# A change to a kernel

A Trainium2 kernel in raw Bass. Each change is traced through the code before it is run; then its result is given, and at the end why.

## The inputs

From the reference program:

~~~python
kernel_name = 'mk_gnn_preln_d4_gnn_r16_f88f90'
~~~

The reference program's inputs, by name, type and shape:

~~~text
x: float32 [6250, 128]
src: int32 [206250]
dst: int32 [206250]
edge_weight: float32 [206250]
L0_gnn_W1: float32 [128, 128]
L0_gnn_b1: float32 [128]
L0_gnn_W2: float32 [128, 128]
L0_gnn_b2: float32 [128]
L1_gnn_Wl: float32 [128, 128]
L1_gnn_bl: float32 [128]
L1_gnn_Wr: float32 [128, 128]
L1_gnn_gn_weight: float32 [128]
L1_gnn_gn_bias: float32 [128]
L1_gnn_mean_scale: float32 [128]
L2_gnn_x_clique: float32 [3125, 128]
L2_gnn_W: float32 [128, 128]
L2_gnn_b: float32 [128]
L3_gnn_W_in: float32 [128, 128]
L3_gnn_b_in: float32 [128]
L3_gnn_W_msg: float32 [128, 128]
L3_gnn_W_ih: float32 [384, 128]
L3_gnn_b_ih: float32 [384]
L3_gnn_W_hh: float32 [384, 128]
L3_gnn_b_hh: float32 [384]
L3_gnn_W_out: float32 [128, 128]
L3_gnn_b_out: float32 [128]
~~~

## The kernel

This version passes the check below. Parts that the changes do not touch are left out, as marked.

~~~python
from contextlib import ExitStack
import concourse.bass as bass
from concourse import mybir
F32 = mybir.dt.float32
F16 = mybir.dt.float16
BF16 = mybir.dt.bfloat16
I32 = mybir.dt.int32
ALU = mybir.AluOpType
ACT = mybir.ActivationFunctionType
AX_X = mybir.AxisListType.X
AX_XY = mybir.AxisListType.XY
P = 128
# ... lines 13 to 25 left out
TILE = 512
# ... lines 27 to 37 left out
SUBS = 7
SHS = NB // SUBS
# ... lines 40 to 48 left out
DEG_BLOCKS = -(-NQUAD * 2 // P)
# ... lines 50 to 52 left out
N_PIECES = NBLK * SUBS
# ... lines 54 to 69 left out
def build_gnn(nc, A, out):
    with ExitStack() as ctx:
# ... lines 72 to 74 left out
        def sem(name):
            if name not in sems:
                sems[name] = ctx.enter_context(nc.semaphore(name))
            return sems[name]
# ... lines 79 to 82 left out
        cells_dram = nc.dram_tensor("edge_counts", (NBLK, SUBS, P, NSUB * PART), F16).ap()
# ... lines 84 to 130 left out
        piece = big.view(0, 2 * NPAD, F16).rearrange("p (s k q n d) -> p s k q n d", s=2, k=SUBS, q=NSUB, n=SHS)
# ... lines 132 to 170 left out
        reach = hs[:].rearrange("p b d -> p (b d)")[0:DEG_BLOCKS, 4 * P:7 * P].rearrange("p (j c) -> p j c", j=3)
# ... lines 172 to 234 left out
        ps = ctx.enter_context(nc.psum_tensor("ps", [P, 8 * TILE], F32))
# ... lines 236 to 241 left out
        p_reach = [ps[0:DEG_BLOCKS, j * TILE:j * TILE + P] for j in range(3)]
# ... lines 243 to 273 left out
        PIECE_CREDIT = 2 * SUBS
# ... lines 275 to 283 left out
        def _(sp):
# ... lines 285 to 339 left out
            def store_half(h, b, par):
                sp.wait_ge(sem("count_taken"), h * SGS + SGS + 2)
                sp.dma_start(cells_dram[bass.ds(b, 1), :, :, par * PART:(par + 1) * PART].rearrange("o k p n -> p (o k) n"),
                             store_slot[:, par, :, :].rearrange("p (k n) d -> p k (n d)", k=SUBS)).then_inc(
# ... lines 344 to 385 left out
            def load_cliques(b, first=False):
                if not first:
                    sp.wait_ge(sem("xc_split"), b + 1)
# ... lines 389 to 396 left out
            def count_sorted():
# ... lines 398 to 428 left out
                for k in range(SUBS):
# ... lines 430 to 441 left out
            def load_pieces(l):
                def load_block(b, par, cliques, width=NSUB, loaded=False):
                    if l == 1:
                        sp.wait_ge(sem("taken"), b + 1)
# ... lines 446 to 449 left out
                    for k in () if loaded else range(SUBS):
                        sp.wait_ge(sem("piece_used"), b * SUBS + used_base(l) + k + 1)
                        sp.sem_inc(sem("passed"), 1)
                        if l == 1:
                            sp.wait_ge(sem("piece_counted"), b * SUBS + k + 1)
                            sp.sem_inc(sem("passed"), 1)
                            sp.wait_ge(sem("piece_counted_act"), b * SUBS + k + 1)
                        load_piece(b, par, k, width)
                    if cliques:
# ... lines 459 to 599 left out
        def _(pe):
# ... lines 601 to 699 left out
            def count_sorted():
# ... lines 701 to 717 left out
                for j in range(3):
                    for t in range(DEG_BLOCKS):
                        n = min(P, TAB - t * P)
                        last = mm(p_reach[j][:, 0:n], pick_row[:, DEG_BLOCKS - 1 - t:2 * DEG_BLOCKS - 1 - t],
# ... lines 722 to 731 left out
            def multiply(l):
                def flip(n, k, par):
                    for c in range(2):
                        pe.wait_ge(sem("flip_copied"), n * 2 + c + 1)
# ... lines 736 to 739 left out
                def mix(n, odd, b, par):
                    pe.wait_ge(sem("flip_copied"), n * 2 + 4)
                    pe.sem_inc(sem("passed"), 1)
                    pe.wait_ge(sem("xc_split"), b + 2)
                    pe.sem_inc(sem("passed"), 1)
                    pe.wait_ge(sem("mix_added"), n + 1)
# ... lines 746 to 751 left out
                def multiply_block(b, par, i, cliques, first=False, width=NSUB):
                    pe.wait_ge(sem("taken"), b + layer_base(l) * (NBLK + 2) + 1)
                    for k in range(SUBS):
                        n = b * SUBS + k
                        pe.sem_inc(sem("passed"), 1)
                        pe.wait_ge(sem(f"piece{par}_{k}"), piece_count(l, par, i))
                        if cliques:
# ... lines 759 to 766 left out
                        if cliques and not (first and k == 0):
# ... lines 768 to 771 left out
                def f():
                    pe.sem_inc(sem("piece_used"), PIECE_CREDIT)
                    cliques = l == 1
                    if cliques:
                        pe.sem_inc(sem("mixed"), 2)
                    pe.wait_ge(sem(f"planes_ready{l}"), NB if l == 1 else NS)
                    multiply_block(0, 0, 0, cliques, first=True)
                    with pe.Fori(0, L2B // 2) as i:
                        multiply_block(i * 2 + 1, 1, i, cliques)
                        multiply_block(i * 2 + 2, 0, i + 1, cliques)
                    if cliques:
                        mix(L2B * SUBS - 1, 0, L2B - 1, 0)
# ... lines 784 to 910 left out
            output(NS - 1)
        @block.scalar
        def _(act):
            def ln_std(i):
                act.wait_ge(sem("ln_var"), i + 2 + NB)
                nc.scalar.activation(rstd[:], rstd[:], ACT.Sqrt).then_inc(sem("ln_std"), 1)
            def stage_agg(i):
                nc.scalar.copy(agg_s[:], sum1[:, bass.ds(i * W, W)]).then_inc(sem("agg_staged"), 1)
            def from_tab(write, tab, first, last, side):
                full = NQUAD // NGT
                over = min(last, NQUAD - full * NGT) - first
                if over > 0:
                    write(tab[:, full * NGT * 2:].rearrange("p (g s) -> p g s", s=2)[:, first:first + over, :],
                          p_tab[side][:, 0:over, :, full])
                t = tab[:, 0:full * NGT * 2].rearrange("p (n g s) -> p g s n", g=NGT, s=2)[:, first:last]
                return write(t, p_tab[side][:, 0:last - first, :, 0:full])
            act.wait_ge(sem("scan_ready"), 1)
            for g in SIGNED:
                nc.scalar.activation(junk[:, 0:NCH], dmax_f, ACT.Sign, bias=sign_base[:, g:g + 1], scale=-1.0,
                                     accum_out=sign_sum[:, g:g + 1]).then_inc(sem("signs"), 1)
                act.drain()
            act.wait_ge(sem("w_rows"), 1)
            nc.scalar.copy(rec_rows[0:RP, :, 2], p_rows).then_inc(sem("rec_filled"), 1)
            act.wait_ge(sem("src_split"), 1)
            nc.scalar.copy(rec_rows[0:RP, :, 1], src_rows_i[0:RP, :]).then_inc(sem("rec_filled"), 1)
            act.wait_ge(sem("starts_in"), 16)
            nc.scalar.copy(dmin_f, dmin_i).then_inc(sem("starts_cast"), 1)
            def high_parts(n, first, last):
                act.wait_ge(sem(f"rec_in{n}"), 32 * (last - first))
                nc.scalar.copy(lo16[:, first:last], rec[:, first:last, :, 0:P, 1]).then_inc(sem("lo_made"), 1)
                nc.scalar.activation(whi16[:, first:last], rec[:, first:last, :, 0:P, 2], ACT.Copy,
                                     scale=w_scale[:]).then_inc(sem("whi_made"), 1)
            act.wait_ge(sem("order_seen"), 1)
            nc.scalar.activation(junk[0:RP, 0:RW * (P - 1)], scr[0:RP, 0:RW * (P - 1)], ACT.Copy,
                                 accum_out=bad4[0:RP, 0:1]).then_inc(sem("order_summed"), 1)
            act.drain()
            act.wait_ge(sem("order_seen"), 2)
            nc.scalar.activation(junk[:, 0:NCH - 1], dmin_f[:, 1:NCH], ACT.Copy,
                                 accum_out=bad4[:, 1:2]).then_inc(sem("order_summed"), 1)
            act.wait_ge(sem("ln_var"), 1)
            nc.scalar.activation(rstd0, rstd0, ACT.Sqrt).then_inc(sem("ln_std"), 1)
            act.wait_ge(sem("w_scale_ready"), 1)
            high_parts(0, *TILES[0])
            act.wait_ge(sem("ln_scaled"), 1)
            for b in range(ACT_ROWS):
                last = nc.scalar.activation(h0[:, b, :], h0[:, b, :], ACT.Relu, bias=shift0[:, b:b + 1],
                                            scale=rstd0[:, b:b + 1])
            last.then_inc(sem("h0_ready"), 1)
            high_parts(1, *TILES[1])
            for n, (first, last) in enumerate(TILES):
                for step, tab in ((0, LO), (2, WHI)):
                    act.wait_ge(sem("flipped"), n * 4 + step + 1)
                    from_tab(lambda t, v: nc.scalar.copy(t, v), tabs[tab], first, last, 0).then_inc(sem("tab_taken0"), 1)
            act.wait_ge(sem("order_known"), 1)
            order = act.value_load(any_order[0:1, 0:1], min_val=0, max_val=1)
            def take_supergroup(h, par, i, s):
                if s == 0:
                    act.wait_ge(sem(f"half_saved{par}"), i * 16 + 16)
                    act.sem_inc(sem("passed"), 1)
                act.wait_ge(sem("count_ready"), h * SGS + s + 1)
                cols = slice(s * SG, (s + 1) * SG)
                nc.scalar.copy(store_slot[:, par, :, cols], p_count[s % 2]).then_inc(sem("count_taken"), 1)
                if s == 0:
                    act.wait_ge(sem("weighed"), h + 1)
                    act.sem_inc(sem("passed"), 1)
                act.wait_ge(sem("weight_ready"), h * SGS + s + 1 + 2 * RING)
                nc.scalar.copy(w32[:, par, :, cols], p_weight[s % 4]).then_inc(sem("weight_taken"), 1)
            def row_std(g):
                act.wait_ge(sem("ln_var"), g + 2)
                nc.scalar.activation(rstd[:, 0:1], rstd[:, 0:1], ACT.Sqrt).then_inc(sem("ln_std"), 1)
            def take_sum(h, par):
                act.wait_ge(sem("lin1"), h + 1)
                act.sem_inc(sem("passed"), 1)
                act.wait_ge(sem("weighed"), h + 3)
                nc.scalar.activation(sum_s[par], p_sum, ACT.Copy, scale=w_unit[:]).then_inc(sem("sum_taken"), 1)
            def take_half(h, par, i, summed=True, normed=True):
                for s in range(SGS):
                    take_supergroup(h, par, i, s)
                    if s == 0 and summed:
                        take_sum(h - 2, par)
# ... lines 991 to 996 stand in the diff
                take_half(1, 1, 0, False, False)
                take_half(2, 0, 1, True, False)
                with act.Fori(1, NHALF // 2) as i:
                    take_half(i * 2 + 1, 1, i)
                    take_half(i * 2 + 2, 0, i + 1)
                take_sum(NB - 2, 1)
                row_std(NB - 3)
                take_sum(NB - 1, 0)
                act.drain()
                act.sem_inc(sem("agg_done"), 1)
                row_std(NB - 2)
                row_std(NB - 1)
            def rows_any():
                def step(g, par):
                    act.wait_ge(sem("lin1"), g + 1)
                    act.sem_inc(sem("passed"), 1)
                    nc.scalar.activation(sum_s[par], agg[:, bass.ds(g * P, P)], ACT.Copy).then_inc(sem("sum_taken"), 1)
                    row_std(g)
                act.wait_ge(sem("agg_done"), 1)
                with act.Fori(0, NB // 2) as i:
                    step(i * 2, 0)
                    step(i * 2 + 1, 1)
                step(NB - 1, 0)
            def idle():
                act.sem_inc(sem("passed"), 1)
            def count_pieces():
                def copy_flip(n, c, odd, par):
                    act.wait_ge(sem("flips"), n * 2 + c + 1)
                    act.sem_inc(sem("passed"), 1)
                    if c == 0:
                        act.wait_ge(sem("mixed"), n + 1)
                    nc.scalar.activation(flipped[:, odd, c, :], p_flip[c], ACT.Copy, scale=xc_unit[:, par, c:c + 1]).then_inc(
                        sem("flip_copied"), 1)
                def count_block(b, par, i, cliques, width=NSUB):
                    for k in range(SUBS):
                        if cliques:
                            if k == 0:
                                act.wait_ge(sem("xc_split"), b + 2)
                                act.sem_inc(sem("passed"), 1)
                            copy_flip(b * SUBS + k, 0, (par + k) % 2, par)
                            copy_flip(b * SUBS + k, 1, (par + k) % 2, par)
                        if k == 0:
                            act.wait_ge(sem("part_added"), b + 1)
                            act.sem_inc(sem("passed"), 1)
                        act.wait_ge(sem(f"piece{par}_{k}"), piece_count(1, par, i))
                        for j in range(KD, SHS):
                            sh = k * SHS + j
                            last = nc.scalar.activation(unused[:, j, 0:width, :], piece[:, par, k, 0:width, j, :], ACT.Copy,
# ... lines 1045 to 1053 stand in the diff
                    count_block(i * 2 + 2, 0, i + 1, True)
                with act.Fori(L2B // 2, NBLK // 2 - 1) as i:
                    count_block(i * 2 + 1, 1, i, False)
                    count_block(i * 2 + 2, 0, i + 1, False)
                count_block(NBLK - 2, 1, NBLK // 2 - 1, False)
                count_block(NBLK - 1, 0, NBLK // 2, False, NSUB // 2)
            act.sem_inc(sem("sum_taken"), 1)
            branch(act, order, rows_any, count_sorted)
            branch(act, order, idle, count_pieces)
            def gelu(i):
                act.wait_ge(sem("biased"), i + 2)
                nc.scalar.activation(f_all[:, bass.ds(i * SB, SB), :], blocks(r_s), ACT.Gelu).then_inc(sem("gelu"), 1)
            act.wait_ge(sem("agg_done"), 2)
            stage_agg(0)
            with act.Fori(0, NS - 1) as i:
                act.wait_ge(sem("lin2"), i + 1)
                stage_agg(i + 1)
                gelu(i)
            gelu(NS - 1)
            with act.Fori(0, NS) as i:
                act.wait_ge(sem("centred"), i + 1)
                nc.scalar.activation(sq_all[:, bass.ds(i * SB, SB), :], f_all[:, bass.ds(i * SB, SB), :],
                                     ACT.Square).then_inc(sem("squared"), 1)
            act.wait_ge(sem("var_ready"), 1)
            nc.scalar.activation(gain[:], gain[:], ACT.Sqrt).then_inc(sem("std_ready"), 1)
            def stage_cliques(i):
                act.wait_ge(sem("lin3"), i + 1)
                nc.scalar.copy(agg_s[:], steps_of(clique_sum, i)).then_inc(sem("agg_staged"), 1)
                act.wait_ge(sem("x_new"), i + 1)
                act.sem_inc(sem("passed"), 1)
                for b in range(SB):
                    last = nc.scalar.activation(r_s[:, b * D:(b + 1) * D], clique_out[:], ACT.Copy,
                                                scale=last_share[:, bass.ds(i * SB + b, 1)])
                last.then_inc(sem("beyond"), 1)
            act.wait_ge(sem("gain_ready"), 1)
            stage_cliques(0)
            with act.Fori(0, NS - 1) as i:
                stage_cliques(i + 1)
                ln_std(i)
            ln_std(NS - 1)
            act.wait_ge(sem("agg_done"), 3)
            act.wait_ge(sem("area_free3"), 1)
            b_in_gate = b_gates["b_ih"][:, 2:3]
            def copy_rows(i):
                act.wait_ge(sem("hT"), i + NS + 1)
                nc.scalar.copy(hT_s[:], pA[:, 0:W]).then_inc(sem("hT_s"), 1)
            def copy_messages(i):
                act.wait_ge(sem("hidden"), i + 1)
                nc.scalar.activation(steps_of(hid2, i % 2), pB[:, 0:W], ACT.Identity, bias=b_in[:]).then_inc(
                    sem("hidden_s"), 1)
                act.wait_ge(sem("hid_sum"), i + 1)
                nc.scalar.copy(ah_s, pC[:, 0:W]).then_inc(sem("hid_sum_s"), 1)
                act.wait_ge(sem("msg_sum"), i + 1)
                nc.scalar.copy(am_s, pD[:, 0:W]).then_inc(sem("msg_sum_s"), 1)
            def sigmoids(i):
                act.wait_ge(sem("r_gate"), i + 1)
                nc.scalar.activation(r_s, pA[:, 0:W], ACT.Sigmoid, bias=b_rz[:, 0:1]).then_inc(sem("r_ready"), 1)
                act.wait_ge(sem("z_gate"), i + 1)
                nc.scalar.activation(z_s, pB[:, 0:W], ACT.Sigmoid, bias=b_rz[:, 1:2]).then_inc(sem("z_ready"), 1)
            def tanh(i):
                act.wait_ge(sem("n_in"), i + 2)
                nc.scalar.activation(n_s, t_s, ACT.Tanh, bias=b_in_gate).then_inc(sem("tanh"), 1)
            copy_rows(0)
            copy_messages(0)
            with act.Fori(0, NS - 1) as i:
                sigmoids(i)
                copy_rows(i + 1)
                tanh(i)
                copy_messages(i + 1)
            sigmoids(NS - 1)
            tanh(NS - 1)
        @block.vector
        def _(dve):
            V = nc.vector
            dve.wait_ge(sem("made"), 6)
            V.tensor_copy(gbase[:], gbase_i[:])
            V.tensor_copy(iota16[:], iota_i)
            V.tensor_copy(lo_pair[:], iota_i[:, 0:P].rearrange("p (n o) -> p n o", o=1).to_broadcast([P, P, 2]))
            V.tensor_copy(cell_pair[:], cell_iota_i.rearrange("p (n o) -> p n o", o=1).to_broadcast([P, CELLS, 2]))
            V.tensor_copy(tile_off[:], tile_off_i[:])
# ... lines 1134 to 1398 left out
            def row_rstd(g):
                dve.wait_ge(sem("ln_std"), g + 2)
                V.reciprocal(rstd[:, 0:1], rstd[:, 0:1])
            def row_norm(par):
                V.tensor_scalar(norm_one, x_row[par], mv[:, 0, 0:1], rstd[:, 0:1], ALU.subtract, ALU.mult).then_inc(
                    sem("x1_read"), 1)
            def halves_of(g):
                return (planes1[:, bass.ds(g, 1), n, :].rearrange("p o n -> p (o n)") for n in range(2))
            def row_relu(g, par):
                dve.wait_ge(sem("h1_out"), g * 16 + 16)
                V.tensor_scalar(new_row[par], norm_one, 0.0, None, ALU.max).then_inc(sem("h1_new"), 1)
                hi, _ = halves_of(g)
                V.tensor_scalar(hi, norm_one, 0.0, SCALE, ALU.max, ALU.mult)
            def row_rest(g, par):
                hi, lo = halves_of(g)
                V.scalar_tensor_tensor(out=lo, in0=new_row[par], scalar=SCALE, in1=hi, op0=ALU.mult,
                                       op1=ALU.subtract).then_inc(sem("planes_ready1"), 1)
            def half_onehots(h, par, summed=True, last=True, oldest=True, first=False):
                for j in range(DUOS):
                    make_onehots(h * DUOS + j, j % RING)
                    if not (first and j == 0):
                        weigh_onehots(h * DUOS + j - 1, (j - 1) % RING)
                    if oldest:
                        if j == 0:
                            row_norm(par)
                        if j == 1:
                            row_relu(h - 4, par)
                        if j == 2:
                            row_rest(h - 4, par)
                    if last:
                        if j == 0:
                            add_bias1(h - 3)
                        if j == 1:
                            leaky()
                        if j == 2:
                            add_x(h - 3, 1 - par)
                        if j == 3:
                            row_stats(1 - par)
                        if j == 4:
                            row_mean()
                        if j == 5:
                            row_var()
                        if j == 7:
                            row_rstd(h - 3)
                    if summed and j == 6:
                        prod1(h - 2, par)
                    dve.drain()
            def row_sum(g, par):
                add_bias1(g)
                dve.drain()
                leaky()
                dve.drain()
                add_x(g, par)
                dve.drain()
                row_stats(par)
                dve.drain()
                row_mean()
                dve.drain()
                row_var()
            def row_planes(g, par):
                row_norm(par)
                dve.drain()
                row_relu(g, par)
                dve.drain()
                row_rest(g, par)
            def row_end(g, par):
                row_rstd(g)
                dve.drain()
                row_planes(g, par)
            def rows_any():
                def step(g, par):
                    prod1(g, par)
                    row_sum(g, par)
                    row_end(g, par)
                    dve.drain()
                with dve.Fori(0, NB // 2) as i:
                    step(i * 2, 0)
                    step(i * 2 + 1, 1)
                step(NB - 1, 0)
                dve.drain()
# ... lines 1479 to 1484 stand in the diff
                half_onehots(3, 1, True, True, False)
                half_onehots(4, 0)
                with dve.Fori(2, NHALF // 2) as i:
                    half_onehots(i * 2 + 1, 1)
                    half_onehots(i * 2 + 2, 0)
                weigh_onehots(NDUO - 1, RING - 1)
                dve.drain()
                for j in range(3):
                    V.tensor_scalar(tabs[LO + j], tabs[KEY], 64.0 * j + 1.0, None, ALU.is_ge)
                V.memset(pick_row[:], 0.0)
                dve.drain()
                V.memset(pick_row[:, DEG_BLOCKS - 1:DEG_BLOCKS], 1.0).then_inc(sem("bad_known"), 1)
                row_planes(NB - 4, 1)
                row_sum(NB - 3, 0)
                prod1(NB - 2, 1)
                row_end(NB - 3, 0)
                row_sum(NB - 2, 1)
                prod1(NB - 1, 0)
                row_end(NB - 2, 1)
                row_sum(NB - 1, 0)
# ... lines 1505 to 1511 stand in the diff
                dve.drain()
                V.tensor_scalar(inv_deg_g, deg_g, 1.0, None, ALU.max)
                dve.drain()
                V.reciprocal(inv_deg_g, inv_deg_g).then_inc(sem("deg_counted"), 1)
                dve.wait_ge(sem("agg_done"), 1)
            def split_cliques(b, par):
                rows = xc_in.rearrange("p (c d) -> p c d", c=2)
                unit = xc_unit[:, par, :]
                dve.wait_ge(sem("xc_loaded"), b * 16 + 16)
                V.tensor_reduce(xc_top, rows, AX_X, ALU.max, apply_absolute_value=True)
                dve.drain()
                V.tensor_scalar(xc_top, xc_top, 1e-30, None, ALU.max)
                dve.drain()
                V.tensor_scalar(unit.bitcast(I32), xc_top.bitcast(I32), 0x7f800000, None, ALU.bitwise_and)
                dve.drain()
                V.reciprocal(xc_inv, unit)
                dve.drain()
                for c in range(2):
                    V.tensor_scalar(xc_plane[:, par, c, 0, :], rows[:, c, :], xc_inv[:, c:c + 1], None, ALU.mult)
                dve.drain()
                for c in range(2):
                    last = V.scalar_tensor_tensor(out=xc_plane[:, par, c, 1, :], in0=rows[:, c, :], scalar=xc_inv[:, c:c + 1],
                                                  in1=xc_plane[:, par, c, 0, :], op0=ALU.mult, op1=ALU.subtract)
                last.then_inc(sem("xc_split"), 1)
            def multiply(l):
                def add_mix(n, k, first=False):
                    dve.wait_ge(sem("mixed"), n + 3)
                    cols = clique_sum[:, k * W:(k + 1) * W]
                    if first:
                        V.tensor_copy(cols, p_mix).then_inc(sem("mix_added"), 1)
                    else:
                        V.tensor_tensor(cols, cols, p_mix, ALU.add).then_inc(sem("mix_added"), 1)
                def take_block(b, par, i, which, cliques, first=False, width=NSUB):
                    if cliques:
                        split_cliques(b, par)
                    if l == 1:
                        for k in range(SUBS):
                            dve.wait_ge(sem(f"piece{par}_{k}"), piece_count(1, par, i))
                            V.tensor_reduce(out_part[:, par, k * SHS:k * SHS + KD],
                                            piece[:, par, k, 0:width, 0:KD, :].rearrange("p q n d -> p n q d"), AX_XY,
                                            ALU.add).then_inc(sem("piece_counted"), 1)
                            if cliques and not (first and k == 0):
                                add_mix(b * SUBS + k - 1, (k + SUBS - 1) % SUBS, first)
                        dve.drain()
                        dve.wait_ge(sem("piece_counted_act"), b * SUBS + 3 * SUBS)
                        V.tensor_tensor(out_cnt[:, which, :], out_cnt[:, which, :], out_part[:, par, :], ALU.add).then_inc(
                            sem("part_added"), 1)
                        dve.drain()
                        dve.wait_ge(sem(f"deg_in{par}"), i * 16 + 16)
                        dve.sem_inc(sem("passed"), 1)
                    n = width * SUBD
                    dve.wait_ge(sem("piece_used"), b * SUBS + used_base(l) + PIECE_CREDIT + SUBS)
                    sums, cols = ps[:, par * TILE:par * TILE + n], (sum1 if l == 1 else agg)[:, bass.ds(b * TD, n)]
                    if l == 1:
                        V.scalar_tensor_tensor(out=cols, in0=sums, scalar=1.0 / SCALE,
                                               in1=inv_deg_s[:, par * TD:par * TD + n], op0=ALU.mult,
                                               op1=ALU.mult).then_inc(sem("taken"), 1)
# ... lines 1569 to 1582 stand in the diff
                        take_block(i * 2 + 1, 1, i, 0, cliques)
                        take_block(i * 2 + 2, 0, i + 1, 0, cliques)
                    if cliques:
                        add_mix(L2B * SUBS - 1, SUBS - 1)
                    with dve.Fori(L2B // 2, NBLK // 2 - 1) as i:
                        take_block(i * 2 + 1, 1, i, 1, False)
                        take_block(i * 2 + 2, 0, i + 1, 1, False)
                    take_block(NBLK - 2, 1, NBLK // 2 - 1, 1, False)
                    take_block(NBLK - 1, 0, NBLK // 2, 1, False, width=NSUB // 2)
                    dve.drain()
                    if cliques:
                        V.tensor_tensor(inv_cnt[:], out_cnt[:, 0, :], out_cnt[:, 1, :], ALU.add)
                        dve.drain()
                        V.tensor_scalar(inv_cnt[:], inv_cnt[:], 1.0, None, ALU.max)
                        dve.drain()
                        V.reciprocal(inv_cnt[:], inv_cnt[:])
                        dve.drain()
                    dve.sem_inc(sem("agg_done"), 1)
                return f
            dve.wait_ge(sem("consts_in"), 16 * N_CONST_LOADS)
            dve.wait_ge(sem("b12_spread"), 1)
            V.tensor_copy(bias1[:], p_lin)
            dve.drain()
            dve.sem_inc(sem("lin1_read"), 1)
            branch(dve, order, both(sum_any(0), rows_any), count_sorted)
            V.tensor_copy(last_clique[:], last_col[:].to_broadcast([P, P]))
            branch(dve, order, both(sum_any(CLIQUES), sum_any(LAYER_1)), multiply(1))
            def over_blocks(t):
                return t[:].rearrange("p (o d) -> p o d", o=1).to_broadcast([P, SB, D])
            def add_bias(i, first=False):
                dve.wait_ge(sem("lin2"), i + 1)
                if not first:
                    dve.wait_ge(sem("gelu"), i)
                V.tensor_tensor(blocks(r_s), blocks(pB[:, 0:W]), over_blocks(bcast["bl"]), ALU.add).then_inc(
                    sem("biased"), 1)
            def copy_rows(i):
                dve.wait_ge(sem("hT"), i + 1)
                V.tensor_copy(hT_s[:], pA[:, 0:W]).then_inc(sem("hT_s"), 1)
            copy_rows(0)
            dve.wait_ge(sem("lin2"), 1)
            copy_rows(1)
            add_bias(0, True)
            with dve.Fori(1, NS - 1) as i:
                dve.wait_ge(sem("lin2"), i + 1)
                copy_rows(i + 1)
                add_bias(i)
            add_bias(NS - 1)
            dve.wait_ge(sem("mean_sum"), 1)
            V.scalar_tensor_tensor(out=scaled_mean[:], in0=pC[:, 0:D], scalar=1.0 / N_NODES, in1=bcast["mean_scale"][:],
                                   op0=ALU.mult, op1=ALU.mult)
            dve.drain()
            with dve.Fori(0, NS) as i:
                f = f_all[:, bass.ds(i * SB, SB), :]
                V.tensor_tensor(f, f, over_blocks(scaled_mean), ALU.subtract).then_inc(sem("centred"), 1)
            V.tensor_tensor(shift[:], bcast["gn_bias"][:], bcast["bc"][:], ALU.add)
            V.tensor_tensor(last_share[:], out_cnt[:, 1, :], inv_cnt[:], ALU.mult)
            dve.wait_ge(sem("clique_lin"), 1)
            V.tensor_copy(clique_out[:], pA[:, 0:D])
            V.tensor_scalar(gain[:], pC[:, 0:D], 1.0 / N_NODES, EPS, ALU.mult, ALU.add).then_inc(sem("var_ready"), 1)
            dve.wait_ge(sem("std_ready"), 1)
            V.reciprocal(scaled_mean[:], gain[:])
            dve.drain()
            V.tensor_tensor(gain[:], scaled_mean[:], bcast["gn_weight"][:], ALU.mult)
            dve.drain()
            dve.sem_inc(sem("gain_ready"), 1)
            dve.sem_inc(sem("x_new"), 1)
            x2 = row_slots[2]
            with dve.Fori(0, NS) as i:
                rows_seen(i)
                dve.wait_ge(sem("lin3"), i + 2)
                dve.wait_ge(sem("beyond"), i + 1)
                n3 = blocks(n_s)
                for b in range(SB):
                    V.scalar_tensor_tensor(out=n3[:, b, :], in0=blocks(pB[:, 0:W])[:, b, :],
                                           scalar=inv_cnt[:, bass.ds(i * SB + b, 1)], in1=blocks(r_s)[:, b, :],
                                           op0=ALU.mult, op1=ALU.add)
                dve.drain()
                dve.wait_ge(sem("norm_rows"), i + 1)
                V.tensor_tensor(n_s, n_s, z_s, ALU.add)
                dve.drain()
# ... lines 1663 to 1729 left out
~~~

## The check

Each version is built for the chip and then run in the instruction-level simulator with its race detector on. The run must end, and the outputs must be finite and agree with the reference within bounds. A version can fail by a data race, a semaphore race, a deadlock, NaN or inf, wrong values, a read of memory that it has not written, or a refusal by the build. The simulator fills memory that was never written with NaN and refuses most reads of bytes that still belong to an earlier tile.

## Change 1, to the kernel above

~~~diff
--- before.py
+++ after.py
@@ -991,6 +991,9 @@
                     if s == 9 and normed:
                         row_std(h - 3)
             def count_sorted():
+                act.sem_inc(sem("piece_counted_act"), 2 * SUBS)
+                act.sem_inc(sem("part_added"), 2)
+                act.sem_inc(sem("flip_copied"), 2)
                 act.sem_inc(sem("count_taken"), 2)
                 act.sem_inc(sem("weight_taken"), 4)
                 take_half(0, 0, 0, False, False)
@@ -1045,9 +1048,6 @@
                                                         accum_out=out_part[:, par, sh:sh + 1])
                         last.then_inc(sem("piece_counted_act"), 1)
                         act.drain()
-                act.sem_inc(sem("piece_counted_act"), 2 * SUBS)
-                act.sem_inc(sem("part_added"), 2)
-                act.sem_inc(sem("flip_copied"), 2)
                 count_block(0, 0, 0, True)
                 with act.Fori(0, L2B // 2) as i:
                     count_block(i * 2 + 1, 1, i, True)
@@ -1479,6 +1479,9 @@
                 dve.wait_ge(sem("rows_written1"), 16)
                 dve.sem_inc(sem("area_free1"), 1)
             def count_sorted():
+                dve.sem_inc(sem("piece_counted"), 2 * SUBS)
+                dve.sem_inc(sem("xc_split"), 1)
+                dve.sem_inc(sem("mix_added"), 1)
                 half_onehots(0, 0, False, False, False, True)
                 half_onehots(1, 1, False, False, False)
                 half_onehots(2, 0, True, False, False)
@@ -1505,7 +1508,8 @@
                 row_end(NB - 1, 0)
                 dve.wait_ge(sem("bad_summed"), 2)
                 for j in range(3):
-                    V.tensor_copy(reach[:, j, :], p_reach[j])
+                    last = V.tensor_copy(reach[:, j, :], p_reach[j])
+                last.then_inc(sem("taken"), 2)
                 dve.drain()
                 for j in range(PAIR):
                     V.tensor_tensor(deg_g[:, :, j], reach[:, j, :], reach[:, j + 1, :], ALU.subtract)
@@ -1569,14 +1573,12 @@
                     else:
                         V.tensor_scalar(cols, sums, 1.0 / SCALE, None, ALU.mult).then_inc(sem("taken"), 1)
                 def f():
-                    dve.sem_inc(sem("taken"), 2)
                     cliques = l == 1
+                    if not cliques:
+                        dve.sem_inc(sem("taken"), 2)
                     if cliques:
                         V.memset(out_cnt[:], 0.0)
                         V.memset(clique_sum[:, (SUBS - 1) * W:SUBS * W], 0.0)
-                        dve.sem_inc(sem("piece_counted"), 2 * SUBS)
-                        dve.sem_inc(sem("xc_split"), 1)
-                        dve.sem_inc(sem("mix_added"), 1)
                         dve.drain()
                     take_block(0, 0, 0, 0, cliques, first=True)
                     with dve.Fori(0, L2B // 2) as i:
~~~

### Trace

1. Hunks in order.
   - ACT `count_sorted`: credits of 14 on `piece_counted_act`, 2 on `part_added` and 2 on `flip_copied` now stand before the halves.
   - ACT `count_pieces`: the same three credits are removed.
   - DVE `count_sorted`: credits of 14 on `piece_counted`, 1 on `xc_split` and 1 on `mix_added` are added at the top.
   - DVE tail: the third `V.tensor_copy(reach[:, j, :], p_reach[j])` carries `.then_inc(sem("taken"), 2)`.
   - DVE `multiply.f`: the `taken` credit stays only for the layer without cliques; the other three credits go.

2. Are the totals kept on both paths? ACT has `branch(act, order, rows_any, count_sorted)` followed by `branch(act, order, idle, count_pieces)`. DVE has the pair `rows_any`/`count_sorted` and then `multiply(1)`. Each pair tests the same `order`, so whoever runs `count_pieces` or `multiply(1)` has run `count_sorted`. The unsorted path receives no credit before or after. Layer 1 `taken` still gains 2 plus one per block, and the other layer gains its 2 through `if not cliques`. The totals agree.

3. Can PE overwrite `p_reach` too soon? `p_reach[j]` lies in banks 0, 1 and 2, while the sums use `ps[:, par * TILE:...]`, banks 0 and 1. Block 0 waits on `pe.wait_ge(sem("taken"), b + layer_base(l) * (NBLK + 2) + 1)`, and the credit is attached to the third copy. The Trainium skill says engine-attached updates fire on completion and that the Vector queue is strict FIFO. Copies 0 and 1 stand before that copy on the same queue. Banks 0 to 2 are therefore read before the value reaches 2.

4. Is the added increment legal? Every printed `then_inc` on a compute instruction uses 1, and the Trainium skill says compute semaphores increment by 1. It names no refusal for a larger amount, while `sem_inc` is printed with 2 and 14. The one update moves `taken` from 0 to 2, so the first two blocks find 1 and 2. This remains a small build risk.

5. Does `flip_copied` = 2 let PE write `p_flip` while ACT still reads PSUM for halves? `flip(0)` needs 1 and 2, both available early. It stands after the `taken` wait of `multiply_block`. Before the copies, DVE ran `row_end(NB - 1, 0)`, whose `row_rstd` waits `ln_std` for g = NB - 1. ACT posts that in `row_std(NB - 1)`, after both last `take_sum` calls and `act.drain()`. All of ACT's half work is complete before `taken` rises.

6. Does `mix_added` = 1 release mix 0 early? `mix` first waits `flip_copied` for n*2+4 = 4 and `xc_split` for b+2 = 2. The credit gives `xc_split` 1, so 2 needs `split_cliques(0)`, inside `multiply(1)` on DVE, after both memsets and their drain. `add_mix` for n = 0 comes later on that same queue. For trip 1, n = 7 needs 8, the credit plus seven additions. The last clique mix, n = L2B*7-1, needs L2B*7, which is met after addition L2B*7-2.

7. Can piece loads on SP start over live bytes? `load_block` waits `taken` for b+1, then `piece_used`, `piece_counted` and `piece_counted_act` for b*7+k+1. With k = 6 and b = 1 that is 14, inside the credits. `piece_used` still comes from PE at the start of its `f`. The remaining gates were satisfied early, but `taken` follows all earlier DVE work and, by step 5, ACT's. For b = 2, `taken` needs 3 and the counts need 15 to 21, so real consumption of block 0 is still required.

8. What now runs beside the loads? DVE's subtracts read `reach`, then `deg_g` and `inv_deg_g` are processed, `last_clique` is written, and two memsets run. `reach` is in `hs`. The addresses of `deg_g` and `inv_deg_g` against `big.view(0, 2 * NPAD, F16)` are left out, as are SP's lines around `deg_counted`. The printed lines show no overlap. In the printed lines, PE's new early work reads DVE results through `planes_ready1`, `piece` and `xc_split`.

9. Can different increments meet one wait? `part_added` is posted by ACT (2) and DVE (1). DVE's first post follows `piece_counted_act` >= 21, credit 14 plus seven ACT posts in block 0, so ACT's credit always precedes it. ACT's b = 2 wait for 3 needs DVE's real addition. The others each have one poster, with the credit earlier in that poster's order.

10. Can `xc_in` be overwritten? `load_cliques(1)` needs `xc_split` 2, so `split_cliques(0)` has finished reading. The early credit satisfies no later clique load.

11. No wait has lost its increment and no credit comes later in its engine's order than before, so no deadlock follows. The riskiest new access is PE's first write to bank 0 after `p_reach[0]` is read; `last.then_inc(sem("taken"), 2)` on the third copy closes it. The residual doubts are an unseen alias of the degree buffers and the increment of 2. The forecast is a pass.

Verdict before the run: it passes the check (chance of passing: 77 in 100).

### Result

The version passed the check. It also gave the right result on a Trainium2 chip.

## Why change 1 passed

A near version failed with a data race:

~~~text
PsumBankConflict: PSUM bank conflict (core 0): PE WRITE(ps) and the earlier DVE READ(ps) both use PSUM bank 2, partitions 0-31, and nothing orders them: the earlier instruction is DVE instruction #2371 and engine PE is only synchronized with DVE instructions through #2368.
Prior Instruction I-10530 : DVE TensorCopy out=[dt.float32@hs_set+768:[[896, 25], [1, 128]]] in=[dt.float32@ps_set+1024:[[4096, 25], [1, 128]]] 
[cut]
~~~

From that version to this one:

~~~diff
--- before.py
+++ after.py
@@ -1480,5 +1480,4 @@
                 dve.sem_inc(sem("area_free1"), 1)
             def count_sorted():
-                dve.sem_inc(sem("taken"), 2)
                 dve.sem_inc(sem("piece_counted"), 2 * SUBS)
                 dve.sem_inc(sem("xc_split"), 1)
@@ -1510,5 +1509,6 @@
                 dve.wait_ge(sem("bad_summed"), 2)
                 for j in range(3):
-                    V.tensor_copy(reach[:, j, :], p_reach[j])
+                    last = V.tensor_copy(reach[:, j, :], p_reach[j])
+                last.then_inc(sem("taken"), 2)
                 dve.drain()
                 for j in range(PAIR):
~~~

The weak point is the start of PE's `multiply_block`, which writes PSUM after `pe.wait_ge(sem("taken"), b + layer_base(l) * (NBLK + 2) + 1)`. DVE still has to read `p_reach[0]` to `p_reach[2]`, in banks 0, 1 and 2. The passing version keeps this right with `last.then_inc(sem("taken"), 2)` on the third `V.tensor_copy(reach[:, j, :], p_reach[j])`, so `taken` cannot leave 0 until the last of these reads completes.

The near version posted `dve.sem_inc(sem("taken"), 2)` at the top of DVE's `count_sorted`. Waits for 1 and 2 were then met long before the copies. Its message names the result: DVE TensorCopy I-10530 reads `ps_set+1024` (bank 2, 25 partitions), PE writes bank 2, and PE is synchronized with DVE only through #2368, while the read is #2371. An offset of 1024 elements is `2 * TILE`, so the read is `p_reach[2]`. The PE instruction is not printed. It is likely a flip product: the sums use banks 0 and 1, and `mix` first waits for `xc_split` 2, which DVE posts only in `split_cliques(0)`, after the copies.

The deciding rule is in the message: accesses by two engines to one bank and quadrant must be ordered. The Trainium skill's PSUM page asks for the same.

The trace in hindsight. The forecast was right. Step 3 decided it: the credit rides on the third copy, so banks 0, 1 and 2 are read first. Recounted: credits of 14 cover the wait for 14; block 0 brings `piece_counted_act` to 21; mix n = 7 needs 8, the credit plus seven.

Step 11 points to bank 0, whereas the near run's pair is in bank 2; the same line closes both. Step 3 named no PE writer of bank 2.

Step 5 rests on left-out flip calls, and step 8 on left-out buffer addresses and on SP's lines around `deg_counted`. Step 4's doubt is settled: the build accepted an increment of 2, and the chip run was right. For step 8 the checker reported no overlap.

To carry over. When a semaphore credit that opens another engine's PSUM writes is moved earlier, list the banks still to be read on the crediting engine, and check that the credit is attached to the last of those reads or comes after its completion, or that another wait before the writes covers those reads, as `taken` does for `flip_copied` in step 5.
